# A change to a kernel

A Trainium2 kernel in raw Bass. Each change is traced through the code before it is run; then its result is given, and at the end why.

## The inputs

The reference program's inputs, by name, type and shape:

~~~text
x: float32 [64, 64, 256]
cond_1024: float32 [64, 256]
mask_Bx1x1xS_ff0: float32 [64, 1, 1, 64]
L0_cond_c_attn_w: float32 [256, 768]
L0_cond_c_attn_b: float32 [768]
L0_cond_c_proj_w: float32 [256, 256]
L0_cond_c_proj_b: float32 [256]
L0_cond_uk_w: float32 [256, 256]
L0_cond_uk_b: float32 [256]
L0_cond_uv_w: float32 [256, 256]
L0_cond_uv_b: float32 [256]
L0_attn_Wq: float32 [256, 256]
L0_attn_bq: float32 [256]
L0_attn_Wk: float32 [256, 256]
L0_attn_bk: float32 [256]
L0_attn_Wv: float32 [256, 256]
L0_attn_bv: float32 [256]
L0_attn_gamma: float32 [256]
L0_attn_beta: float32 [256]
L0_cond2_Wx: float32 [256, 1024]
L0_cond2_Wh: float32 [256, 1024]
L0_cond2_b: float32 [1024]
L0_ffn_w_gate: float32 [704, 256]
L0_ffn_w_up: float32 [704, 256]
L0_ffn_w_down: float32 [256, 704]
~~~

## The kernel

This version passes the check below. Parts that the changes do not touch are left out, as marked.

~~~python
from contextlib import ExitStack
import concourse.bass as bass
from concourse import mybir
from concourse.alu_op_type import AluOpType as ALU
F32 = mybir.dt.float32
F16 = mybir.dt.float16
BF16 = mybir.dt.bfloat16
ACT = mybir.ActivationFunctionType
AX = mybir.AxisListType
B = 64
S = 64
D = 256
H = 16
HD = D // H
FF = 704
BLK = 16
P = 128
C = D // P
NT = B * S // P
KEYS = S + 1
SLOT = 32
O_SLOTS = 3 * H // 4
# ... lines 23 to 28 left out
W_A = 32.0
# ... lines 30 to 33 left out
SCORE = W_A * W_A * HD ** 0.5
# ... lines 35 to 45 left out
class Tile:
    def __init__(self, loop, b):
        self.loop, self.b, self.parity = loop, b, b % 2
    def number(self):
        return self.b if self.loop is None else self.loop * 2 + self.b
    def pair(self):
        return self.b // 2 if self.loop is None else self.loop + self.b // 2
    def count(self, nth=1, per=1, back=0):
        c = per * (self.b - back) + nth
        return c if self.loop is None else self.loop * (2 * per) + c
    def pair_count(self, back=0):
        c = 16 * (self.b // 2 - back + 1)
        return c if self.loop is None else self.loop * 16 + c
def after(eng, sem, value):
    if isinstance(value, int) and value <= 0:
        return
    eng.wait_ge(sem, value)
# ... lines 63 to 77 left out
class Fp4:
    STEPS = 6
    SCALED = 4
    def __init__(self, sb, name, n, room=None, small=None):
# ... lines 82 to 87 left out
    def round(self, dve, src, n, work, count, magnet_ready, ready_count, steps=range(1, STEPS + 1)):
# ... lines 89 to 91 left out
        run = {
            1: lambda: dve.tensor_reduce(self.amax[:, 0:nb], src, AX.X, ALU.max, apply_absolute_value=True),
            2: lambda: dve.tensor_scalar(self.scale[:, 0:nb], self.amax[:, 0:nb], 1.0 / 6.0, 1e-12, ALU.mult, ALU.max),
            3: lambda: dve.reciprocal(self.inverse[:, 0:nb], self.scale[:, 0:nb]),
            4: lambda: dve.scalar_tensor_tensor(out=blocks(self.value, n), in0=src, scalar=NUDGE,
                                                in1=spread(self.inverse, n), op0=ALU.mult, op1=ALU.mult),
            5: lambda: dve.scalar_tensor_tensor(out=v, in0=mag, scalar=1.25 * MAGIC, in1=v, op0=ALU.max, op1=ALU.subtract),
            6: lambda: dve.scalar_tensor_tensor(out=v, in0=mag, scalar=1.25 * MAGIC, in1=v, op0=ALU.max, op1=ALU.subtract),
# ... lines 100 to 109 left out
def program(nc, ctx, inp, out):
    (x, cond, mask, attn_w, attn_b, proj_w, proj_b, uk_w, uk_b, uv_w, uv_b, wq, bq, wk, bk, wv, bv,
     gamma, beta, lstm_wx, lstm_wh, lstm_b, w_gate, w_up, w_down) = inp
    def sb(name, shape, dt=F32):
        return ctx.enter_context(nc.sbuf_tensor(name, shape, dt))
    def sem(name):
        return ctx.enter_context(nc.semaphore(name))
    pair01 = ctx.enter_context(nc.psum_tensor("bank01", [P, 2 * 512], F32))
    bank2 = ctx.enter_context(nc.psum_tensor("bank2", [P, 512], F32))
    bank = [pair01[:, 0:512], pair01[:, 512:1024], bank2[:, :]]
    wide = ctx.enter_context(nc.psum_tensor("bank345", [P, 3 * 512], F32))
    bank += [wide[:, 512 * i:512 * i + 512] for i in range(3)]
    pair67 = ctx.enter_context(nc.psum_tensor("bank67", [P, 2 * 512], F32))
    bank += [pair67[:, 0:512], pair67[:, 512:1024]]
    o_ps5 = bank[5][:, 0:2 * (HD + 1) * O_SLOTS].rearrange("p (h m n) -> p h m n", m=2, n=HD + 1)
    o_ps1 = bank[1][:, 512 - 2 * (HD + 1) * (H - O_SLOTS):512].rearrange("p (h m n) -> p h m n", m=2, n=HD + 1)
    x_tiles = x.rearrange("b s d -> (b s) d").rearrange("(n p) d -> n p d", p=P)
    mask_rows = mask.rearrange("b u v s -> b (u v s)")
    x1_dram = nc.dram_tensor("x1_rows", (B * S, D), F32, kind="Internal").ap()
    x1_tiles = x1_dram.rearrange("(n p) d -> n p d", p=P)
    x1_steps = x1_dram.rearrange("(b s) d -> s b d", s=S)
    out_steps = out.rearrange("b s d -> s b d")
    bias_dram = nc.dram_tensor("bias_rows", (3, 3 * D + 3 * D + G4), BF16, kind="Internal").ap()
    vimg_dram = nc.dram_tensor("image_values", (B, 2 * H * SLOT), F16, kind="Internal").ap()
    ident = sb("ident", [P, P])
    ident16 = sb("ident16", [P, P], F16)
    head_mask = sb("head_mask", [P, P])
    head_col = sb("head_col", [P, P // HD])
    causal = sb("causal", [P, KEYS])
    ones_bf = sb("ones_bf", [96, P], BF16)
    neg_half = sb("neg_half", [P, 1])
    eps_ln = sb("eps_ln", [P, 1])
    x1T16 = [sb(f"x1T16_{i}", [P, C, B, S], F16) for i in range(2)]
    x1T_room = [t[:, :, :, :].rearrange("p c b s -> p (c b s)").bitcast(F32) for t in x1T16]
    bias_cols = sb("bias_cols", [P, BIAS_C])
    bias_part = sb("bias_part", [P, 3, BIAS_C], BF16)
    bias_rows = sb("bias_rows_sb", [96, 6 * D], BF16)
    bias_bf = {"attn": bias_rows[:, 0:3 * D], "proj": bias_rows[:, 3 * D:4 * D], "kv2": bias_rows[:, 4 * D:6 * D],
               "lstm": sb("lstm_b_bf", [96, 2, 4, P], BF16)}
    attn16 = sb("attn16", [P, 2, C, 3 * D], F16)
    proj16 = sb("proj16", [P, 2, C, D], F16)
    lin16 = sb("lin16", [P, 2, C, 3 * D], F16)
    wx16 = sb("wx16", [P, 2, C, G4], F16)
    wh16 = sb("wh16", [P, 2, C, G4], F16)
    gu16 = sb("gu16", [P, 2, C, 2 * FF], F16)
    dn16 = sb("dn16", [P, 2, FFC, D], F16)
    img_wT = sb("img_wT", [P, C, 2 * D])
    img_b = sb("img_b", [B, 2 * D])
    cond_sb = sb("cond_sb", [B, D])
    condT = sb("condT", [P, C, B])
    img_rows = sb("img_rows", [B, 2 * D])
    kimg16 = sb("kimg16", [B, H, 4, HD], F16)
    vimg16 = sb("vimg16", [B, 2, H, SLOT], F16)
    kimgT = sb("kimgT", [P, H // 2, B], F16)
    gamma_sb = sb("gamma_sb", [P, D])
    beta_sb = sb("beta_sb", [P, D])
    bq_sb = sb("bq_sb", [P, C])
    x_in = sb("x_in", [P, 2, D])
    xT16 = sb("xT16", [P, 2, D], F16)
    qk16 = sb("qk16", [P, 2 * H, 4, HD], F16)
    qT = sb("qT", [P, H // 2, P], F16)
    kT = sb("kT", [P, H // 2, 2, KEYS], F16)
    v16 = sb("v16", [KEYS, 2, 2, 2, H, SLOT], F16)
    mask_in = sb("mask_in", [P, 2, S])
    add_mask = sb("add_mask", [P, KEYS])
    prob = sb("prob", [P, H, KEYS])
# ... lines 176 to 182 stand in the diff
    y_rows = sb("y_rows", [P, D])
    yT16 = sb("yT16", [P, 2, D], F16)
    q2T = sb("q2T", [P, C, P])
    k2 = sb("k2", [P, D])
    v2 = sb("v2", [P, C, P + 2])
    kv_bd = sb("kv_bd", [P, 2, C, P + P // HD])
    den = sb("den", [P, H])
    den_rec = sb("den_rec", [P, H])
    ctx_rows = sb("ctx_rows", [P, D])
    res_rows = sb("res_rows", [P, D])
    stats = sb("stats", [P, 6])
    mean_var = sb("mean_var", [P, 2])
    var_eps = sb("var_eps", [P, 1])
    rstd = sb("rstd", [P, 1])
    z_rows = sb("z_rows", [P, D])
    zg_rows = sb("zg_rows", [P, D])
    x_res = sb("x_res", [P, D])
    xb_rows = sb("xb_rows", [P, D])
    x1_rows = sb("x1_rows_sb", [P, D])
    sig = sb("sig", [P, 6 * B])
    tan_g = sb("tan_g", [P, 2 * B])
    cell = sb("cell", [P, 2 * B])
    fc = sb("fc", [P, 2 * B])
    ig = sb("ig", [P, 2 * B])
    warm = sb("warm", [P, 1])
    tan_c = [bank[e][:, 6 * B:8 * B] for e in range(2)]
    h_rows = sb("h_rows", [P, 2, 2, P])
    h16 = sb("h16", [P, 2, C, B], F16)
    fp4_x = Fp4(sb, "x", D, small=(bank[2][:, 0:D // BLK], bank[2][:, D // BLK:2 * D // BLK]))
    fp4_h = Fp4(sb, "h", FF, small=(wide[:, 2 * FF:2 * FF + FF // BLK], wide[:, 2 * FF + FF // BLK:2 * FF + 2 * FF // BLK]))
    xq = sb("xq", [P, D])
    xqT16 = sb("xqT16", [P, 2, D], F16)
    hqT16 = sb("hqT16", [P, 2, FFC, P], F16)
    ffn_room = sb("ffn_room", [P, 3 * FFC * D])
    at = 0
    ffn = []
    for n in (FF, FF, FF, FF, FFC * P, 2 * D, 2 * D):
        ffn.append(ffn_room[:, at:at + n])
        at += n
    gate_sig, silu, up_rows, hid, hq = ffn[0:5]
    x1_res, out_rows = [a.rearrange("p (q d) -> p q d", q=2) for a in ffn[5:7]]
    fp4_w = {k: Fp4(sb, f"w_{k}", FFC * D, (ffn_room[:, FFC * D * i:FFC * D * (i + 1)],
                                            hqT16[:, :, :, :].rearrange("p a k n -> p (a k n)").bitcast(BF16)))
             for i, k in enumerate(FP4_JOBS)}
    names = """ident_zero v16_zero consts_pool consts_dve w_ps w_hi w_done bias_work bias_stored split_hi scaled_w ffn_ps ffn_hi ffn_done
        cond_ps img_ps img_work kimg_ps vimg_ready vimg_stored setup_done quant_w
        xT_ps xT_hi xT_lo qkv_ps qk_hi qk_split v_hi v_lo qT_ps kT_ps qT_sb kT_sb kimg_in
        mask_ready scores_ps masked max_ready shifted probs p_hi p_lo pT_ps pv_ps
        o_copied o_sums o_added o_norm onT_ps onT_hi onT_lo y_ps y_sb yT_ps yT_hi yT_lo q2_ps q2_sb kv2_ps k2_sb v2_sb
        kv_ps kv_masked ctx_ps den_ready den_inv ctx_div resid stats_ready mean_ready var_ready
        rstd_ready z_ready zg_ready xb_ready x1_ready x1_ps x1T_hi x1T_lo x1_stored
        gates_ps sig_if sig_o tanh_g i_g cell_ready tanh_c h_ready h_hi h_lo
        hT_ps magnet_w magnet_x magnet_h up_sb quant_x xq_ready xq_ps xqT_hi xqT_lo gate_ps up_ps gate_sig_ready gate_done hid_ready
        quant_h hq_ready hq_ps hqT_hi hqT_lo down_ps out_ready""".split()
    s = {name: sem(name) for name in names}
    x_loaded = [sem(f"x_loaded{i}") for i in range(2)]
    mask_loaded = [sem(f"mask_loaded{i}") for i in range(2)]
    vimg_loaded = [sem(f"vimg_loaded{i}") for i in range(2)]
    xres_loaded = sem("xres_loaded")
    pT_sb = [sem(f"pT_sb{g}") for g in range(4)]
    x1_loaded = [sem(f"x1_loaded{i}") for i in range(2)]
    out_stored = [sem(f"out_stored{i}") for i in range(2)]
    w_loaded = {k: sem(f"w_loaded_{k}") for k in ("img_b",) +
                ("attn", "proj", "wx", "wh", "wq", "wk", "wv", "uk", "uv", "gate", "up", "down", "small", "cond", "bias_cols",
                 "bias")}
    block = ctx.enter_context(nc.Block())
# ... lines 249 to 316 left out
    FFN_AT = {(NT - 2, "outer"): range(0, 2), (NT - 2, "heads"): range(2, 4), (NT - 1, "outer"): range(4, 6),
# ... lines 318 to 320 left out
    def x1_part(eng, t, part):
        src = bank[2][:, D:2 * D].rearrange("p (c n) -> p c n", c=C)
        dst = [x1T16[i][:, :, bass.ds(t.number() * 2, 2), :].rearrange("p c b s -> p c (b s)") for i in range(part + 1)]
        if part == 0:
            last = eng.copy(dst[0], src)
        else:
            last = eng.tensor_tensor(dst[1], src, dst[0], ALU.subtract)
        last.then_inc(s["x1T_lo" if part else "x1T_hi"], 1)
    def mask_count(t):
        c = 32 * (t.b // 2 + 1)
        return c if t.loop is None else t.loop * 32 + c
# ... lines 332 to 334 left out
    def probs_copy(eng, copy, t, g):
        eng.wait_ge(s["pT_ps"], t.count(g + 1, 4))
        after(eng, s["pv_ps"], t.count(g - 1, 4))
        copy(pT[:, g % 2, :, :, :].rearrange("k a r n -> k (a r n)"), bank[3 + g % 2].bitcast(F16)[0:KEYS, :])\
            .then_inc(pT_sb[g], 1)
    def lo_part(dve, dst, src, factor, high):
        return dve.scalar_tensor_tensor(out=dst, in0=src, scalar=factor, in1=high, op0=ALU.mult, op1=ALU.subtract)
# ... lines 342 to 346 left out
    def _(sp):
# ... lines 348 to 388 left out
        def step(tiles):
            t1, _, t3, _, t5 = tiles
            if t1:
                q = t1.parity
                after(sp, s["xT_ps"], t1.count(back=2))
                if t1.loop is not None or t1.b > 0:
                    sp.dma_start(x_in[:, q, :], x_tiles[t1.number()]).then_inc(x_loaded[q], 16)
                after(sp, s["mask_ready"], t1.count(back=2))
                for b in range(2):
                    row = mask_rows[t1.number() * 2 + b]
                    sp.dma_start(mask_in[64 * b:64 * b + 64, q, :], row.partition_broadcast(S)).then_inc(mask_loaded[q], 16)
# ... lines 400 to 402 left out
                    sp.wait_ge(s["vimg_stored"], 16)
                after(sp, s["pv_ps"], t1.count(4, 4, back=2))
                sp.dma_start(v16[S:KEYS, q].rearrange("k b t h c -> k b (t h c)"),
                             vimg_dram[bass.ds(t1.number() * 2, 2), :].rearrange("(o b) n -> o b n", o=1))\
                    .then_inc(vimg_loaded[q], 16)
                if t1.loop is None and t1.b == 0:
                    late_loads()
            if t3:
                after(sp, s["xb_ready"], t3.count(back=1))
                sp.dma_start(x_res[:, :], x_tiles[t3.number()]).then_inc(xres_loaded, 16)
            if t5:
                sp.wait_ge(s["x1_ready"], t5.count())
                sp.dma_start(x1_tiles[t5.number()], x1_rows[:, :]).then_inc(s["x1_stored"], 16)
        pipeline(sp, 5, step, first=10)
        sp.wait_ge(s["x1_stored"], 16 * NT)
        def step(tiles):
            _, _, _, t = tiles
            if t:
                q = t.parity
                after(sp, s["out_ready"], t.count(back=2))
                if t.loop is None and t.b == 0:
                    sp.wait_ge(s["ffn_done"], len(ffn_plan))
                for e in range(2):
                    sp.dma_start(x1_res[64 * e:64 * e + 64, q, :], x1_steps[t.number() * 2 + e]).then_inc(x1_loaded[q], 16)
                after(sp, s["out_ready"], t.count())
                for e in range(2):
                    sp.dma_start(out_steps[t.number() * 2 + e], out_rows[64 * e:64 * e + 64, q, :]).then_inc(out_stored[q], 16)
        pipeline(sp, 4, step, first=6)
        for q in range(2):
            sp.wait_ge(out_stored[q], 16 * NT)
    @block.gpsimd
    def _(pool):
        pool.memset(ident[:, :], 0.0).then_inc(s["ident_zero"], 1)
        pool.wait_ge(s["ident_zero"], 1)
        pool.affine_select(out=ident[:, :], in_=ident[:, :], compare_op=ALU.not_equal, fill=1.0, base=0,
                           pattern=[[-1, P]], channel_multiplier=1).then_inc(s["consts_pool"], 1)
        pool.memset(head_mask[:, :], 1.0)
        pool.memset(head_col[:, :], 1.0)
        pool.memset(causal[:, :], 0.0)
        pool.memset(ones_bf[:, :], 1.0)
        pool.memset(neg_half[:, :], -0.5)
        pool.memset(eps_ln[:, :], EPS_LN).then_inc(s["ident_zero"], 1)
        pool.wait_ge(s["ident_zero"], 2)
        hm = head_mask[:, :].rearrange("p (h d) -> p h d", d=HD)
        pool.affine_select(out=hm, in_=hm, compare_op=ALU.is_ge, fill=0.0, base=0,
                           pattern=[[-HD, P // HD], [0, HD]], channel_multiplier=1)
        pool.affine_select(out=head_col[:, :], in_=head_col[:, :], compare_op=ALU.is_ge, fill=0.0, base=0,
                           pattern=[[-HD, P // HD]], channel_multiplier=1)
        c = causal[0:S, 0:S]
        pool.affine_select(out=c, in_=c, compare_op=ALU.is_ge, fill=MASK_OUT * SCORE, base=0,
                           pattern=[[-1, S]], channel_multiplier=1).then_inc(s["ident_zero"], 1)
        pool.wait_ge(s["ident_zero"], 3)
        pool.affine_select(out=hm, in_=hm, compare_op=ALU.is_ge, fill=0.0, base=HD - 1,
                           pattern=[[HD, P // HD], [0, HD]], channel_multiplier=-1)
        pool.affine_select(out=head_col[:, :], in_=head_col[:, :], compare_op=ALU.is_ge, fill=0.0, base=HD - 1,
                           pattern=[[HD, P // HD]], channel_multiplier=-1).then_inc(s["consts_pool"], 1)
        pool.wait_ge(s["setup_done"], 1)
        def shift(t, e):
            r = slice(8 * e, 8 * e + 8)
            pool.wait_ge(s["max_ready"], t.count(e + 1, 2))
            pool.tensor_tensor(prob[:, r, :], prob[:, r, :], row_max[:, r, None].to_broadcast([P, 8, KEYS]),
                               ALU.subtract).then_inc(s["shifted"], 1)
        def probs_lo(t, e):
            r = slice(8 * e, 8 * e + 8)
            pool.wait_ge(s["p_hi"], t.count(e + 1, 2))
# ... lines 468 to 473 stand in the diff
                pool.wait_ge(s["zg_ready"], t5.count())
                pool.wait_ge(s["xb_ready"], t5.count())
# ... lines 476 to 489 stand in the diff
                pool.tensor_tensor(xb_rows[:, :], x_res[:, :], beta_sb[:, :], ALU.add).then_inc(s["xb_ready"], 1)
                if t4.loop is None and t4.b in SCALE_AT:
                    k = SCALE_AT[t4.b]
                    f, n = FP4_JOBS.index(k), N_FP4[k]
                    pool.wait_ge(s["quant_w"], Fp4.STEPS * (f + 1))
                    pool.tensor_tensor(blocks(fp4_w[k].value, n), blocks(fp4_w[k].value, n), spread(fp4_w[k].scale, n),
                                       ALU.mult).then_inc(s["scaled_w"], 1)
                pool.wait_ge(s["ctx_div"], t4.count())
                pool.wait_ge(s["y_sb"], t4.count())
                after(pool, s["z_ready"], t4.count(back=1))
                pool.tensor_tensor(res_rows[:, :], ctx_rows[:, :], y_rows[:, :], ALU.add).then_inc(s["resid"], 1)
                pool.wait_ge(s["mean_ready"], t4.count())
# ... lines 502 to 509 stand in the diff
            if t4:
                pool.wait_ge(s["quant_h"], t4.count(Fp4.STEPS, Fp4.STEPS))
                after(pool, s["hq_ps"], t4.count(back=1))
                pool.tensor_tensor(blocks(hq, FF), blocks(fp4_h.value, FF), spread(fp4_h.scale, FF),
                                   ALU.mult).then_inc(s["hq_ready"], 1)
            if t2:
                pool.wait_ge(s["quant_x"], t2.count(Fp4.STEPS, Fp4.STEPS))
                after(pool, s["xq_ps"], t2.count(back=1))
                pool.tensor_tensor(blocks(xq, D), blocks(fp4_x.value, D), spread(fp4_x.scale, D),
                                   ALU.mult).then_inc(s["xq_ready"], 1)
        pipeline(pool, 4, step)
    @block.tensor
    def _(pe):
        pe.wait_ge(s["consts_pool"], 1)
        pe.wait_ge(w_loaded["cond"], 16)
        for c in range(C):
            last = pe.transpose(bank[6][:, B * c:B * c + B], cond_sb[:, P * c:P * c + P], ident[0:B, 0:B])
        last.then_inc(s["cond_ps"], 1)
        ps_units = [p for p in plan if p[3] is not None]
        for k, u, i, i_ps in ps_units:
            loaded(pe, k)
            if i_ps >= len(SETUP_BANKS):
                pe.wait_ge(s["w_done"], ps_units[i_ps - len(SETUP_BANKS)][2] + 1)
            for dst, src in u[0](bank[SETUP_BANKS[i_ps % len(SETUP_BANKS)]]):
                p = src.shape[0]
                last = pe.transpose(dst, src, ident[0:p, 0:p])
            last.then_inc(s["w_ps"], 1)
            if k == "uv":
                pe.wait_ge(s["w_done"], i + 1)
                pe.wait_ge(s["img_work"], 1)
                for c in range(C):
                    last = pe.matmul(bank[7][0:B, :], condT[:, c, :], img_wT[:, c, :], start=c == 0, stop=c == C - 1)
                last.then_inc(s["img_ps"], 1)
            if k == "wv":
                pe.wait_ge(s["img_work"], 6)
                pe.wait_ge(s["consts_dve"], 2)
                k16 = kimg16[:, :, :, :].rearrange("b (g e) r d -> b g (e r d)", e=2)
                dst = bank[6].bitcast(F16)
                for g in range(H // 2):
                    last = pe.transpose(dst[:, B * g:B * g + B], k16[:, g, :], ident16[0:B, 0:B])
                last.then_inc(s["kimg_ps"], 1)
        def product(dst, lhs, rhs, first):
            for c in range(C):
                for a, b in parts3:
                    last = pe.matmul(dst, lhs(a, c), rhs(b, c), start=first and c == 0 and a == b,
                                     stop=c == C - 1 and (a, b) == parts3[-1], skip_group_check=True)
            return last
        def bias(dst, name, lo, hi):
            pe.matmul(dst, ones_bf[:, :], bias_bf[name][:, lo:hi], start=True, stop=False, skip_group_check=True)
        def x_transpose(t):
            pe.wait_ge(x_loaded[t.parity], t.pair_count())
            after(pe, s["masked"], t.count(2, 2, back=1))
            for c in range(C):
                last = pe.transpose(bank[0][:, P * c:P * c + P], x_in[:, t.parity, P * c:P * c + P], ident[:, :])
            last.then_inc(s["xT_ps"], 1)
        def qkv(t):
            pe.wait_ge(s["xT_lo"], t.count())
            if t.loop is None and t.b == 0:
                pe.wait_ge(s["consts_pool"], 2)
                pe.wait_ge(w_loaded["bias"], 16 * 6)
                pe.wait_ge(s["setup_done"], 1)
            after(pe, s["x1T_lo"], t.count(back=5))
            lhs = lambda a, c: xT16[:, a, P * c:P * c + P]
            for dst, lo, hi in ((bank[2], 0, 2 * D), (bank[1][:, 0:D], 2 * D, 3 * D)):
                if lo:
# ... lines 575 to 578 left out
        def qk_transpose(t):
            rows = qk16[:, :, :, :].rearrange("p (g e) r d -> p g (e r d)", e=2)
            for dst, g0, done in ((bank[0], 0, "qT_ps"), (bank[2], H // 2, "kT_ps")):
                pe.wait_ge(s["qk_split"], t.count(2 if g0 else 1, 2))
                for g in range(H // 2):
                    last = pe.transpose(dst.bitcast(F16)[:, P * g:P * g + P], rows[:, g0 + g, :], ident16[:, :])
                last.then_inc(s[done], 1)
        def scores_ready(t, e):
            if e == 0:
                pe.wait_ge(s["qT_sb"], t.count())
                pe.wait_ge(s["kT_sb"], t.count())
                pe.wait_ge(s["kimg_in"], t.count())
                pe.wait_ge(s["v_lo"], t.count())
            else:
                pe.wait_ge(s["masked"], t.count(1, 2))
        def scores(t, e):
            for g in range(4):
                for b in range(2):
                    for side in range(2):
                        r, q = slice(64 * side, 64 * side + 64), slice(64 * b, 64 * b + 64)
                        last = pe.matmul(bank[side][q, KEYS * g:KEYS * g + KEYS], qT[r, 4 * e + g, q],
                                         kT[r, 4 * e + g, b, :], start=True, stop=True, skip_group_check=True)
            last.then_inc(s["scores_ps"], 1)
        def probs_transpose(t, g):
# ... lines 603 to 608 left out
            for part in range(2):
                for r in range(4):
                    last = pe.transpose(dst[0:KEYS, P * (4 * part + r):P * (4 * part + r) + P],
                                        p16[:, part, 4 * g + r, :], ident16[:, :])
            last.then_inc(s["pT_ps"], 1)
        def attend(t, g):
            pe.wait_ge(pT_sb[g], t.count())
            if g == 0:
                pe.wait_ge(s["v_lo"], t.count())
                pe.wait_ge(vimg_loaded[t.parity], t.pair_count())
                after(pe, s["o_norm"], t.count(back=1))
            for r in range(4):
                head = 2 * (4 * (g // 2) + r) + g % 2
                slot = (head, head, H // 2 + r, r)[g]
                dst = o_ps1 if g == 3 else o_ps5
                for a, n in ((0, 2), (1, 1)):
                    for b in range(2):
                        q = slice(64 * b, 64 * b + 64)
                        out = dst[q, slot, 0:n, :]
                        last = pe.matmul(out if n == 2 else out[:, 0, :], pT[:, g % 2, a, r, q],
                                         v16[:, t.parity, b, 0:n, head, 0:HD + 1] if n == 2
                                         else v16[:, t.parity, b, 0, head, 0:HD + 1],
# ... lines 631 to 689 left out
        def lstm_products(t, e):
            at = t.number() * 2 + e
# ... lines 692 to 706 left out
        def step(tiles):
            t1, t2, t3, t4, t5 = tiles
# ... lines 709 to 729 left out
            ffn_transpose(t4, "heads")
# ... lines 731 to 745 left out
            if t5:
                if not t4:
                    ffn_transpose(t5, "end")
# ... lines 749 to 751 left out
                if not t1:
                    pe.wait_ge(s["x1T_lo"], t5.count(back=1))
                rows_transpose(t5, bank[2][:, D:2 * D], x1_rows, "x1_ready", "x1_ps")
# ... lines 755 to 779 left out
        def h_transpose(t, e):
            pe.wait_ge(s["h_ready"], t.count(e + 1, 2))
            pe.transpose(bank[e][:, 0:P], h_rows[:, t.parity, e, :], ident[:, :]).then_inc(s["hT_ps"], 1)
# ... lines 783 to 829 left out
    def _(act):
# ... lines 831 to 851 left out
        def exp(t, e):
            act.wait_ge(s["shifted"], t.count(e + 1, 2))
            r = slice(8 * e, 8 * e + 8)
            act.activation(prob[:, r, :], prob[:, r, :], ACT.Exp, scale=1.0 / SCORE).then_inc(s["probs"], 1)
# ... lines 856 to 865 left out
        def step(tiles):
            t1, t2, t3, t4, t5 = tiles
            if t3:
# ... lines 869 to 871 left out
                if t2:
                    act.wait_ge(s["masked"], t2.count(2, 2))
                act.copy(o_sum[:, O_SLOTS:H, :], o_ps1[:, :, 1, 0:HD]).then_inc(s["o_copied"], 1)
# ... lines 875 to 895 left out
            if t1:
                hi(t1, qk16[:, :, 0, :], bank[2].rearrange("p (h d) -> p h d", d=HD), "qkv_ps", "qk_hi", "kT_ps")
            if t2:
                probs_hi(t2, 1)
            if t1:
                after(act, s["pv_ps"], t1.count(4, 4, back=2))
                for b in range(2):
                    last = act.copy(v16[0:S, t1.parity, b, 0, :, 0:HD],
# ... lines 904 to 908 left out
            if t1:
                act.wait_ge(s["qT_ps"], t1.count())
                after(act, s["scores_ps"], t1.count(2, 2, back=1))
# ... lines 912 to 914 left out
            ffn_hi(t4, "heads", "ctx", "mean")
# ... lines 916 to 922 left out
            if t5:
                if not t4:
                    ffn_hi(t5, "end")
                act.wait_ge(s["x1_ps"], t5.count())
                x1_part(act, t5, 0)
# ... lines 928 to 975 left out
    def _(dve):
# ... lines 977 to 981 left out
        dve.memset(qk16[:, :, 3, :], 0.0)
        dve.memset(v2[:, :, P:P + 2], 1.0)
        dve.memset(cell[:, :], 0.0)
        dve.memset(add_mask[:, S:KEYS], 0.0)
# ... lines 986 to 990 left out
        dve.memset(v16[0:S, :, :, 0, :, HD:HD + 1], W_A)
# ... lines 992 to 997 left out
        def image_rows():
# ... lines 999 to 1002 left out
            dve.tensor_tensor(img_rows[:, :], bank[7][0:B, :], img_b[:, :], ALU.add).then_inc(work, 1)
            dve.wait_ge(work, 2)
            dve.tensor_scalar(kimg16[:, :, 0, :], rows_of(0), W_A, None, ALU.mult)
            dve.tensor_scalar(kimg16[:, :, 2, :], rows_of(0), W_A, None, ALU.mult).then_inc(work, 1)
            dve.tensor_scalar(vimg16[:, 0, :, 0:HD], rows_of(1), W_A, None, ALU.mult).then_inc(work, 1)
            dve.wait_ge(work, 4)
            dve.scalar_tensor_tensor(out=kimg16[:, :, 1, :], in0=rows_of(0), scalar=W_A, in1=kimg16[:, :, 0, :],
                                     op0=ALU.mult, op1=ALU.subtract).then_inc(work, 1)
            dve.scalar_tensor_tensor(out=vimg16[:, 1, :, 0:HD], in0=rows_of(1), scalar=W_A, in1=vimg16[:, 0, :, 0:HD],
                                     op0=ALU.mult, op1=ALU.subtract).then_inc(work, 1)
# ... lines 1013 to 1015 left out
            dve.tensor_tensor(h16[:, 1, :, :], condT[:, :, :], h16[:, 0, :, :], ALU.subtract).then_inc(s["h_lo"], 1)
# ... lines 1017 to 1019 left out
        for (name, n, _), factor in zip(BIASES, (W_A, W_P, W_L, W_L, 1.0)):
            last = dve.tensor_scalar(bias_cols[:, at:at + n], bias_cols[:, at:at + n], factor, None, ALU.mult)
            at += n
        last.then_inc(work, 1)
        for i in range(3):
# ... lines 1025 to 1027 left out
            dve.tensor_tensor(bias_cols[:, :], bias_cols[:, :], bias_part[:, i, :], ALU.subtract).then_inc(work, 1)
# ... lines 1029 to 1031 left out
        for k, u, i, i_ps in plan:
# ... lines 1033 to 1042 left out
            if k == "wv":
                dve.wait_ge(s["kimg_ps"], 1)
                dve.tensor_copy(kimgT[:, :, :],
                                bank[6].bitcast(F16)[:, 0:H // 2 * B].rearrange("p (g b) -> p g b", b=B))
        dve.wait_ge(s["w_done"], len(plan))
        dve.wait_ge(s["consts_pool"], 2)
        dve.tensor_copy(causal[S:P, :], causal[0:S, :]).then_inc(s["v16_zero"], 1)
        dve.wait_ge(s["v16_zero"], 2)
        dve.wait_ge(w_loaded["small"], 16 * 3)
        dve.engine_nop().then_inc(s["setup_done"], 1)
        def weight_round(k, steps):
            f, n = FP4_JOBS.index(k), N_FP4[k]
            if 1 in steps:
                loaded(dve, k)
            fp4_w[k].round(dve, raw_of[k][:, 0:n], n, s["quant_w"], lambda j: f * Fp4.STEPS + j, s["magnet_w"], f + 1, steps)
        def split_lo(k, dst, n):
            dve.wait_ge(s["split_hi"], n)
            dve.tensor_tensor(dst[:, 1], raw(k, C, G4), dst[:, 0], ALU.subtract)
        chores = {(0, 0): [lambda: weight_round("down", [1, 2, 3])],
                  (1, 0): [lambda: split_lo("wx", wx16, 1), lambda: weight_round("down", [4])],
                  (2, 0): [lambda: split_lo("wh", wh16, 2), lambda: weight_round("down", [5])],
                  (3, 0): [lambda: weight_round("down", [6]), lambda: weight_round("gate", [1])],
                  (4, 0): [lambda: weight_round("gate", [2, 3, 4])],
                  (5, 0): [lambda: weight_round("gate", [5, 6])],
                  (6, 0): [lambda: weight_round("up", [1, 2, 3])],
                  (7, 0): [lambda: weight_round("up", [4])],
                  (8, 0): [lambda: weight_round("up", [5, 6])]}
        def chore(t, half):
            if t and t.loop is None:
                for do in chores.get((t.b, half), []):
                    do()
        def lo(t, dst, src, high, ready, done):
            dve.wait_ge(s[ready], t.count())
            dve.tensor_tensor(dst, src, high, ALU.subtract).then_inc(s[done], 1)
        def masked(t, e):
            if e == 0:
                dve.wait_ge(s["mask_ready"], t.count())
            dve.wait_ge(s["scores_ps"], t.count(e + 1, 2))
            after(dve, s["p_lo"], t.count(e + 1, 2, back=1))
            for side in range(2):
                at = 8 * e + 4 * side
                last = dve.tensor_tensor(prob[:, at:at + 4, :],
                                         bank[side][:, 0:4 * KEYS].rearrange("p (r k) -> p r k", k=KEYS),
                                         add_mask[:, None, :].to_broadcast([P, 4, KEYS]), ALU.add)
            last.then_inc(s["masked"], 1)
        def maxima(t, e):
            dve.wait_ge(s["masked"], t.count(e + 1, 2))
            after(dve, s["shifted"], t.count(e + 1, 2, back=1))
            dve.tensor_reduce(row_max[:, 8 * e:8 * e + 8], prob[:, 8 * e:8 * e + 8, :], AX.X, ALU.max)\
                .then_inc(s["max_ready"], 1)
        def ffn_lo(t4, place):
            for i in ffn_units(t4, place):
                dve.wait_ge(s["ffn_hi"], i + 1)
                _, ps, high, dst, factor = ffn_plan[i]
                lo_part(dve, dst, ps(bank[FFN_BANKS[i % len(FFN_BANKS)]]), factor, high).then_inc(s["ffn_done"], 1)
        def step(tiles):
            t1, t2, t3, t4, t5 = tiles
            ctx_ps = bank[7][:, 0:C * (P + P // HD)].rearrange("p (m n) -> p m n", m=C)
            if t1:
                after(dve, s["qkv_ps"], t1.count(back=1))
                lo(t1, xT16[:, 1, :], bank[0][:, 0:D], xT16[:, 0, :], "xT_hi", "xT_lo")
            if t3:
                dve.wait_ge(s["o_copied"], t3.count())
                after(dve, s["o_norm"], t3.count(back=1))
                for h0, ps in ((0, o_ps5), (O_SLOTS, o_ps1)):
                    last = dve.reciprocal(o_rec[:, h0:h0 + ps.shape[1]], ps[:, :, 0, HD])
                last.then_inc(s["o_sums"], 1)
                for h0, ps in ((0, o_ps5), (O_SLOTS, o_ps1)):
# ... lines 1111 to 1121 stand in the diff
                after(dve, s["onT_ps"], t3.count(back=1))
                h = H // 2
                dve.tensor_tensor(o_rows[:, 0:h, :], o_sum[:, 0:h, :], o_rec[:, 0:h, None].to_broadcast([P, h, HD]), ALU.mult)
                for e in range(2):
                    r = slice(h + 4 * e, h + 4 * e + 4)
                    last = dve.tensor_tensor(o_rows[:, h:H, :].rearrange("p (r e) d -> p e r d", e=2)[:, e], o_sum[:, r, :],
                                             o_rec[:, r, None].to_broadcast([P, 4, HD]), ALU.mult)
                last.then_inc(s["o_norm"], 1)
            chore(t1, 0)
            if t1:
                dve.wait_ge(s["qk_hi"], t1.count())
                heads = bank[2].rearrange("p (h d) -> p h d", d=HD)
# ... lines 1134 to 1140 stand in the diff
                    ps = bank[7 - b][:, 0:C * (P + 2)].rearrange("p (m n) -> p m n", m=C)
                    dve.tensor_tensor(kv_bd[:, b, :, 0:P], ps[:, :, 0:P], head_mask[:, None, :].to_broadcast([P, C, P]), ALU.mult)
                    last = dve.tensor_tensor(kv_bd[:, b, :, P:], ps[:, :, P:P + 1].to_broadcast([P, C, P // HD]),
# ... lines 1144 to 1149 stand in the diff
                    last = dve.tensor_tensor(v16[0:S, t1.parity, b, 1, :, 0:HD],
# ... lines 1151 to 1156 stand in the diff
                    .then_inc(s["den_ready"], 1)
            if t1:
                dve.wait_ge(s["kT_ps"], t1.count())
                after(dve, s["scores_ps"], t1.count(2, 2, back=1))
                dve.tensor_copy(kT[:, :, :, 0:S], bank[2].bitcast(F16).rearrange("p (g b n) -> p g b n", b=2, n=S))\
                    .then_inc(s["kT_sb"], 1)
            if t4:
                dve.wait_ge(s["den_ready"], t4.count())
                dve.reciprocal(den_rec[:, :], den[:, :]).then_inc(s["den_inv"], 1)
                dve.wait_ge(s["den_inv"], t4.count())
                after(dve, s["resid"], t4.count(back=1))
                for m in range(C):
                    r = den_rec[:, 8 * m:8 * m + 8, None].to_broadcast([P, 8, HD])
                    last = dve.tensor_tensor(ctx_rows[:, P * m:P * m + P].rearrange("p (h d) -> p h d", d=HD),
                                             ctx_ps[:, m, 0:P].rearrange("p (h d) -> p h d", d=HD), r, ALU.mult)
                last.then_inc(s["ctx_div"], 1)
                ffn_lo(t4, "ctx")
            if t3:
                lo(t3, onT16[:, 1, :], bank[6][:, 0:D], onT16[:, 0, :], "onT_hi", "onT_lo")
            ffn_lo(t4, "heads")
            if t2:
                probs_copy(dve, dve.tensor_copy, t2, 2)
            if t1:
                masked(t1, 0)
            if t2:
                probs_copy(dve, dve.tensor_copy, t2, 3)
            if t4:
                dve.wait_ge(s["resid"], t4.count())
                dve.bn_stats(stats[:, :], res_rows[:, :]).then_inc(s["stats_ready"], 1)
                dve.wait_ge(s["stats_ready"], t4.count())
                after(dve, s["var_ready"], t4.count(back=1))
            if t1:
                maxima(t1, 0)
            if t4:
                dve.bn_aggr(mean_var[:, :], stats[:, :]).then_inc(s["mean_ready"], 1)
                ffn_lo(t4, "mean")
            if t3:
# ... lines 1194 to 1204 stand in the diff
                if not t4:
                    ffn_lo(t5, "end")
                dve.wait_ge(s["x1T_hi"], t5.count())
                x1_part(dve, t5, 1)
            chore(t1, 1)
        pipeline(dve, 5, step, first=10)
        dve.memset(hq[:, FF:], 0.0)
        def lstm_cell(t, e):
            n = t.count(e + 1, 2)
            dve.wait_ge(s["sig_if"], n)
            dve.tensor_tensor(fc[:, :], sig[:, 2 * B:4 * B], cell[:, :], ALU.mult)
            dve.wait_ge(s["tanh_g"], n)
            dve.tensor_tensor(ig[:, :], sig[:, 0:2 * B], tan_g[:, :], ALU.mult).then_inc(s["i_g"], 1)
            dve.wait_ge(s["i_g"], n)
            dve.tensor_tensor(cell[:, :], fc[:, :], ig[:, :], ALU.add).then_inc(s["cell_ready"], 1)
        def lstm_h(t, e):
            n = t.count(e + 1, 2)
            dve.wait_ge(s["sig_o"], n)
            dve.wait_ge(s["tanh_c"], n)
            dve.tensor_tensor(h_rows[:, t.parity, e, :], sig[:, 4 * B:6 * B], tan_c[e], ALU.mult).then_inc(s["h_ready"], 1)
        def lstm_lo(t, e):
            dve.wait_ge(s["h_hi"], t.count(e + 2, 2))
            dve.tensor_tensor(h16[:, 1, :, :].rearrange("p c b -> p (c b)"), bank[e][:, 0:P],
                              h16[:, 0, :, :].rearrange("p c b -> p (c b)"), ALU.subtract).then_inc(s["h_lo"], 1)
        K = Fp4.STEPS
        def quant_h(t, steps):
            fp4_h.round(dve, hid[:, :], FF, s["quant_h"], lambda k: t.count(k, K), s["magnet_h"], t.count(), steps)
        def quant_x(t, steps):
            fp4_x.round(dve, h_rows[:, t.parity, :, :].rearrange("p e u -> p (e u)"), D, s["quant_x"], lambda k: t.count(k, K), s["magnet_x"], t.count(), steps)
        def store_rows(t):
            q = t.parity
            dve.wait_ge(s["down_ps"], t.count())
            dve.wait_ge(x1_loaded[q], mask_count(t))
            after(dve, out_stored[q], out_count(t))
            dve.scalar_tensor_tensor(out=out_rows[:, q, :], in0=pair67[:, FFC * P:FFC * P + D], scalar=1.0 / W_D,
                                     in1=x1_res[:, q, :], op0=ALU.mult, op1=ALU.add).then_inc(s["out_ready"], 1)
        def step(tiles):
            t1, t2, t3, t4, t5 = tiles
            if t1:
                lstm_cell(t1, 0)
            if t5:
                store_rows(t5)
            if t1:
                lstm_h(t1, 0)
            if t4:
                quant_h(t4, [5, 6])
            if t2:
                dve.wait_ge(s["h_ready"], t2.count(2, 2))
                after(dve, s["xq_ready"], t2.count(back=1))
                quant_x(t2, range(1, 5))
            if t1:
                lstm_lo(t1, 0)
            if t3:
                dve.wait_ge(s["gate_sig_ready"], t3.count())
                dve.scalar_tensor_tensor(out=silu[:, :], in0=wide[:, 0:FF], scalar=1.0 / W_G, in1=gate_sig[:, :],
                                         op0=ALU.mult, op1=ALU.mult).then_inc(s["gate_done"], 1)
            if t2:
                quant_x(t2, [5])
            if t1:
                lstm_cell(t1, 1)
            if t2:
                quant_x(t2, [6])
            if t1:
                lstm_h(t1, 1)
            if t4:
                dve.wait_ge(s["hqT_hi"], t4.count())
                dve.tensor_tensor(hqT16[:, 1, :, :], pair67[:, 0:FFC * P].rearrange("p (k n) -> p k n", n=P),
                                  hqT16[:, 0, :, :], ALU.subtract).then_inc(s["hqT_lo"], 1)
            if t3:
                dve.wait_ge(s["up_ps"], t3.count())
                dve.wait_ge(s["gate_done"], t3.count())
                dve.scalar_tensor_tensor(out=hid[:, :], in0=wide[:, FF:2 * FF], scalar=1.0 / W_G, in1=silu[:, :],
                                         op0=ALU.mult, op1=ALU.mult).then_inc(s["hid_ready"], 1)
# ... lines 1278 to 1283 left out
            if t2:
                dve.wait_ge(s["xqT_hi"], t2.count())
                dve.tensor_tensor(by_chunk(xqT16[:, 1, :]), by_half(bank[2][:, D:2 * D]), by_chunk(xqT16[:, 0, :]),
                                  ALU.subtract).then_inc(s["xqT_lo"], 1)
# ... lines 1288 to 1290 left out
def kernel(**inputs):
# ... lines 1292 to 1300 left out
    out = nc.dram_tensor("out", (B, S, D), F32, kind="ExternalOutput").ap()
    build(nc, args, out)
    return run_bass_kernel_spmd(nc, [arrays], core_ids=[0]).results[0]["out"]
~~~

## The check

Each version is built for the chip and then run in the instruction-level simulator with its race detector on. The run must end, and the outputs must be finite and agree with the reference within bounds. A version can fail by a data race, a semaphore race, a deadlock, NaN or inf, wrong values, a read of memory that it has not written, or a refusal by the build. The simulator fills memory that was never written with NaN and refuses most reads of bytes that still belong to an earlier tile.

## Change 1, to the kernel above

~~~diff
--- before.py
+++ after.py
@@ -176,7 +176,7 @@
     row_max = sb("row_max", [P, H])
     p16 = sb("p16", [P, 2, H, KEYS], F16)
     pT = sb("pT", [KEYS, 2, 2, 4, P], F16)
-    o_rec = sb("o_rec", [P, H])
+    o_rec = bank[5][:, 512 - H:512]
     o_sum = sb("o_sum", [P, H, HD])
     o_rows = sb("o_rows", [P, H, HD])
     onT16 = sb("onT16", [P, 2, D], F16)
@@ -468,6 +468,14 @@
             pool.tensor_tensor(p16[:, 1, r, :], prob[:, r, :], p16[:, 0, r, :], ALU.subtract).then_inc(s["p_lo"], 1)
         def step(tiles):
             t1, t2, _, t4, t5 = tiles
+            if t2:
+                shift(t2, 1)
+                probs_lo(t2, 0)
+                probs_lo(t2, 1)
+            if t1:
+                after(pool, s["scores_ps"], t1.count(2, 2, back=1))
+                pool.tensor_copy(kT[:, :, :, S:KEYS].rearrange("p h b o -> p h (b o)"),
+                                 kimgT[:, :, bass.ds(t1.number() * 2, 2)]).then_inc(s["kimg_in"], 1)
             if t5:
                 pool.wait_ge(s["z_ready"], t5.count())
                 pool.tensor_tensor(zg_rows[:, :], z_rows[:, :], gamma_sb[:, :], ALU.mult).then_inc(s["zg_ready"], 1)
@@ -476,14 +484,6 @@
                 after(pool, s["x1_ps"], t5.count(back=1))
                 after(pool, s["x1_stored"], t5.count(per=16, nth=16, back=1))
                 pool.tensor_tensor(x1_rows[:, :], zg_rows[:, :], xb_rows[:, :], ALU.add).then_inc(s["x1_ready"], 1)
-            if t2:
-                shift(t2, 1)
-                probs_lo(t2, 0)
-                probs_lo(t2, 1)
-            if t1:
-                after(pool, s["scores_ps"], t1.count(2, 2, back=1))
-                pool.tensor_copy(kT[:, :, :, S:KEYS].rearrange("p h b o -> p h (b o)"),
-                                 kimgT[:, :, bass.ds(t1.number() * 2, 2)]).then_inc(s["kimg_in"], 1)
             if t4:
                 pool.wait_ge(xres_loaded, t4.count(per=16, nth=16))
                 after(pool, s["x1_ready"], t4.count(back=1))
@@ -502,8 +502,14 @@
                 pool.tensor_tensor(var_eps[:, :], mean_var[:, 1:2], eps_ln[:, :], ALU.add).then_inc(s["var_ready"], 1)
                 pool.wait_ge(s["var_ready"], t4.count())
                 pool.tensor_tensor(rstd[:, :], var_eps[:, :], neg_half[:, :], ALU.pow).then_inc(s["rstd_ready"], 1)
+            if t4:
+                pool.wait_ge(s["rstd_ready"], t4.count())
+                after(pool, s["zg_ready"], t4.count(back=1))
             if t1:
                 shift(t1, 0)
+            if t4:
+                pool.tensor_scalar(z_rows[:, :], res_rows[:, :], mean_var[:, 0:1], rstd[:, 0:1], ALU.subtract, ALU.mult)\
+                    .then_inc(s["z_ready"], 1)
         pipeline(pool, 5, step, first=10)
         def step(tiles):
             _, t2, _, t4 = tiles
@@ -1111,11 +1117,6 @@
                     r = slice(h0, h0 + ps.shape[1])
                     last = dve.tensor_tensor(o_sum[:, r, :], ps[:, :, 0, 0:HD], o_sum[:, r, :], ALU.add)
                 last.then_inc(s["o_added"], 1)
-            if t1:
-                dve.wait_ge(mask_loaded[t1.parity], mask_count(t1))
-                after(dve, s["masked"], t1.count(2, 2, back=1))
-                dve.scalar_tensor_tensor(out=add_mask[:, 0:S], in0=mask_in[:, t1.parity, :], scalar=SCORE,
-                                         in1=causal[:, 0:S], op0=ALU.mult, op1=ALU.add).then_inc(s["mask_ready"], 1)
             if t3:
                 dve.wait_ge(s["o_sums"], t3.count())
                 dve.wait_ge(s["o_added"], t3.count())
@@ -1134,7 +1135,7 @@
                 for h0, lo_at, hi_at in ((0, 2, 1), (H, 1, 2)):
                     r = slice(h0, h0 + H)
                     dve.tensor_tensor(qk16[:, r, lo_at, :], heads[:, r, :], qk16[:, r, 0, :], ALU.subtract)
-                    dve.tensor_copy(qk16[:, r, hi_at, :], qk16[:, r, 0, :]).then_inc(s["qk_split"], 1)
+                    dve.tensor_copy(qk16[:, r, hi_at, :], heads[:, r, :]).then_inc(s["qk_split"], 1)
             if t4:
                 dve.wait_ge(s["kv_ps"], t4.count())
                 for b in range(2):
@@ -1144,6 +1145,11 @@
                                              head_col[:, None, :].to_broadcast([P, C, P // HD]), ALU.mult)
                 last.then_inc(s["kv_masked"], 1)
                 ffn_lo(t4, "outer")
+            if t5:
+                dve.wait_ge(s["rstd_ready"], t5.count())
+                after(dve, s["zg_ready"], t5.count(back=1))
+                dve.tensor_scalar(z_rows[:, :], res_rows[:, :], mean_var[:, 0:1], rstd[:, 0:1], ALU.subtract, ALU.mult)\
+                    .then_inc(s["z_ready"], 1)
             if t1:
                 dve.wait_ge(s["v_hi"], t1.count())
                 for b in range(2):
@@ -1151,6 +1157,11 @@
                                              bank[1][64 * b:64 * b + 64, 0:D].rearrange("p (h d) -> p h d", d=HD),
                                              v16[0:S, t1.parity, b, 0, :, 0:HD], ALU.subtract)
                 last.then_inc(s["v_lo"], 1)
+            if t1:
+                dve.wait_ge(mask_loaded[t1.parity], mask_count(t1))
+                after(dve, s["masked"], t1.count(2, 2, back=1))
+                dve.scalar_tensor_tensor(out=add_mask[:, 0:S], in0=mask_in[:, t1.parity, :], scalar=SCORE,
+                                         in1=causal[:, 0:S], op0=ALU.mult, op1=ALU.add).then_inc(s["mask_ready"], 1)
             if t4:
                 dve.wait_ge(s["ctx_ps"], t4.count())
                 dve.tensor_scalar(den[:, :].rearrange("p (m h) -> p m h", m=C), ctx_ps[:, :, P:], EPS_DENOM, None, ALU.max)\
@@ -1194,11 +1205,6 @@
                 lo(t3, yT16[:, 1, :], bank[6][:, D:2 * D], yT16[:, 0, :], "yT_hi", "yT_lo")
             if t1:
                 masked(t1, 1)
-            if t4:
-                dve.wait_ge(s["rstd_ready"], t4.count())
-                after(dve, s["zg_ready"], t4.count(back=1))
-                dve.tensor_scalar(z_rows[:, :], res_rows[:, :], mean_var[:, 0:1], rstd[:, 0:1], ALU.subtract, ALU.mult)\
-                    .then_inc(s["z_ready"], 1)
             if t1:
                 maxima(t1, 1)
             if t5:
~~~

### Trace

1. The hunks, in order.
   - `o_rec` moves from its own SBUF tensor to `bank[5][:, 512 - H:512]`, which is PSUM bank 5, columns 496 to 511.
   - Pool: `shift(t2, 1)`, both `probs_lo` calls and the `kimg_in` copy move ahead of the `t5` block (buffers `prob`, `p16`, `kT`).
   - Pool: `t4` gains waits on `rstd_ready` and `zg_ready`. After `shift(t1, 0)` it gains a `tensor_scalar` writing `z_rows`, which increments `z_ready`.
   - Vector: the `add_mask` / `mask_ready` block leaves its place before the `o_rows` products.
   - Vector: the `hi_at` copy now reads `heads` (bank 2) instead of `qk16[:, r, 0, :]`.
   - Vector: a `z_rows` `tensor_scalar` for `t5` appears after `ffn_lo(t4, "outer")`, incrementing `z_ready`.
   - Vector: the mask block reappears after `v_lo`.
   - Vector: the old `t4` `z_rows` block is removed.

2. `o_rec` in bank 5. `o_ps5` covers `2 * (HD + 1) * O_SLOTS` = 2 * 17 * 12 = 408 columns, so 496 to 511 do not overlap it. The dtype is fp32, so the 4-byte write rule holds. The writer is `dve.reciprocal(o_rec[:, ...], ps[:, :, 0, HD])`, with one PSUM input. The readers multiply `o_sum` (SBUF) by `o_rec`, again one PSUM tensor input, which the Trainium skill's PSUM page permits. GpSimd never names `o_rec`.

3. Can another engine be in bank 5 at that time? The Scalar copies of the o banks finish before `dve.wait_ge(s["o_copied"], t3.count())`. The next tile's matmuls come after `after(pe, s["o_norm"], t.count(back=1))`. That increment is on the last reader of `o_rec`, so the new reads lie inside the window that `attend` already respects. The first read follows `dve.wait_ge(s["o_sums"], t3.count())`, so the bytes are written. The values of `FFN_BANKS` and `SETUP_BANKS` are in lines left out; nothing printed puts another user in bank 5 in this window.

4. The `hi_at` copy. Slot 0 is made by `hi(t1, qk16[:, :, 0, :], bank[2]...)`. Does the fresh fp32 to fp16 conversion give the same number? It converts the same source to the same dtype; the body of `hi` is left out, but the `lo_at` line subtracts slot 0 from `heads` unscaled, so no factor is involved. The read comes after `dve.wait_ge(s["qk_hi"], t1.count())`, and the tensor engine overwrites bank 2 only after `qk_split` reaches its second count, which this very copy raises. For the first half, `qT_ps` goes to bank 0, a different bank. This closes.

5. The mask move. The users are `masked(t1, 0)`, which waits `mask_ready` and stands later in the vector step, and the loader, which waits `mask_ready` with `back=2`. The `mask_loaded` wait and the `masked` back=1 wait travel with the block. Nothing between its old and new places waits on this tile's `mask_ready` in the printed lines; the first half of `scores` waits `qT_sb`, `kT_sb`, `kimg_in` and `v_lo`. No cycle appears.

6. The Pool reorder. `shift(t2, 1)` waits `max_ready` of count 2 for the tile that was `t1` in the previous step. `maxima(t1, 1)` of that step raises it, and it no longer stands behind the `t4` `z_rows` block. `probs_lo` needs `p_hi` from the Scalar engine. The `zg` work merely comes later, and its consumers are the x1 transposes at the end of the step and the store of `x1_rows`. No circular wait is visible in the printed lines.

7. The two `z_rows` writers. Does one replace the other? Tile 0 is `t4` in step 3. Pool computes `rstd`, waits `rstd_ready` >= 1, does `shift(t1, 0)`, then writes `z_rows` and raises `z_ready` to 1. In step 4 tile 0 is `t5`. The vector engine waits `rstd_ready` >= 1; `after(dve, s["zg_ready"], t5.count(back=1))` has value 0 and returns at once. It then writes `z_rows` again and raises `z_ready` a second time. Both writers exist for every tile.

8. What orders the reader against the second writer? Pool in step 4 runs `pool.wait_ge(s["z_ready"], t5.count())`, value 1, then reads `z_rows` into `zg_rows`. Pool's own increment from step 3 meets this wait, so Pool need not wait for the vector write. In the other direction, the vector write waits only for `zg_ready` of the previous tile, not tile 0. `zg_ready` = 1 is awaited by no vector instruction before that write. The vector write of `z_rows` and the Pool read of `z_rows` for tile 0 are therefore unordered on the printed semaphores.

9. The first pair of accesses may be worse: Pool's write at the end of step 3 against the vector write in step 4. `rstd_ready` is raised before Pool's write, so it gives no order. Could a roundabout chain order them, from Pool's later `shifted` through the Scalar engine to `qk_hi`? The Scalar lines that would decide this are left out. Even if that chain holds, it orders only the two writes; the `zg` read of step 8 comes after Pool's `shift(t2, 1)` and stays unordered.

10. A middle trip, tile n (counting from 0), step n + 4. `z_ready` may already hold n + 1 increments before the vector engine's write for tile n, because each earlier tile contributes two. Pool's wait for n + 1 can be met without the vector engine's increment for tile n. Further, Pool's `res_rows` write for the next tile waits `z_ready` with `back=1`, so it may overwrite `res_rows` while the vector copy of `z` still reads it. `rstd` and `mean_var` are exposed in the same way: Pool's `rstd` write is not held by the vector `z`. The last tile behaves alike in the drain steps.

11. Is the Pool `tensor_scalar` itself legal? Its operands `res_rows`, `mean_var`, `rstd` and `z_rows` are all SBUF, so GpSimd touches no PSUM. Its read of `rstd` comes after a wait on `rstd_ready`, which suits the skill's GPSIMD page on the cores not being ordered by program order. Its `mean_var` was covered by `mean_ready`.

12. Weighing. The moves of `o_rec`, the mask and the `hi_at` copy close. The duplicated `z_rows` computation does not: two engines write one buffer per tile, and the consumer's wait is satisfied by the first. Unordered accesses appear at tile 0. Both writers compute the same value for tile 0, so wrong numbers are not what shows first. The forecast is a data race on `z_rows`.

Verdict before the run: it fails with a data race (chance of passing: 3 in 100).

### Result

The version failed with a data race.

~~~text
RaceCondition: Single-core race (core 0)
READ(z_rows) without proper synchronization with prior op WRITE(z_rows) which is DVE instruction #170, but this READ is only synchronized with DVE instructions through #155.
Prior Instruction I-9567 : DVE TensorScalarPtr wait:S[rstd_ready]>=1 out=[dt.float32@z_rows_set:[[256, 128], [1, 256]]] in=[dt.float32@res_rows_set:[[256, 128], [1, 256]], dt.float32@mean_var_set:[[2, 128], [1, 1]], dt.float32@rstd_set:[[1, 128], [1, 1]]] op0=AluOpType.subtract reverse0=False op1=AluOpType.mult reverse1=False apply_transpose=False is_tensor_scalar_addr=False is_scalar_tensor_tensor=False is_tensor_tensor_scan=False negate_second_output=False  update:S[z_ready]++1
Current Instruction I-503 :  PL TensorTensor wait:S[z_ready]>=1 out=[dt.float32@zg_rows_set:[[256, 128], [1, 256]]] in=[dt.float32@z_rows_set:[[256, 128], [1, 256]], dt.float32@gamma_sb_set:[[256, 128], [1, 256]]] op=AluOpType.mult  update:S[zg_ready]++1
~~~

## Trying a fix

Steps 7 and 8 found this. DVE's I-9567, #170, is the second `z_rows` write for tile 0; Pool's I-503 waits `z_ready` >= 1, already met by Pool's own write, so it knows DVE only through #155. One writer per tile must remain.

~~~diff
--- before.py
+++ after.py
@@ -503,12 +503,6 @@
                 pool.wait_ge(s["var_ready"], t4.count())
                 pool.tensor_tensor(rstd[:, :], var_eps[:, :], neg_half[:, :], ALU.pow).then_inc(s["rstd_ready"], 1)
-            if t4:
-                pool.wait_ge(s["rstd_ready"], t4.count())
-                after(pool, s["zg_ready"], t4.count(back=1))
             if t1:
                 shift(t1, 0)
-            if t4:
-                pool.tensor_scalar(z_rows[:, :], res_rows[:, :], mean_var[:, 0:1], rstd[:, 0:1], ALU.subtract, ALU.mult)\
-                    .then_inc(s["z_ready"], 1)
         pipeline(pool, 5, step, first=10)
         def step(tiles):
~~~

With the Pool copy gone, `z_ready` rises once per tile, from the Vector write, so the waits before `zg_rows` and `res_rows` count that write. It waits only on Pool work of the step before, so no cycle appears, and `bn_aggr` follows it on the same engine. The remaining risk is `o_rec` in bank 5: `FFN_BANKS` is not printed, and a late user of that bank could still collide. Chance of passing: 85 in 100.

The patched version passed the check.

The run confirms that one `z_rows` write per tile, on the vector engine, passes, including with `o_rec` in bank 5; the patched version was not run on a chip. The patch cures the fault and adds no wait. It gives up Pool's copy of the operation and keeps the vector write one step later. The `FFN_BANKS` worry rested on left-out lines. No hunk was tested alone.

## Why change 1 failed

The deciding rule comes from the code and the message: a wait by itself covers a write only if it cannot be met before that write is complete. In the kernel before the change, the printed lines give `z_rows` one writer, the vector engine, which also raised `z_ready` once per tile, so Pool's wait could be met only after the write it needed.

On a chip the accesses would be equally unordered. Both writers take the same `res_rows`, `mean_var` and `rstd`, so the rewrite should carry nearly the same values; whether the output would suffer is not run and not settled by the Trainium skill.

The trace in hindsight. Steps 7 and 8 decided it.

Step 10 is false in these three places. "it may overwrite `res_rows` while the vector copy of `z` still reads it": Pool's `res_rows` write also waits `ctx_div` at `t4.count()`, which the vector queue raises after that step's `z_rows` operation. "Pool's `rstd` write is not held by the vector `z`": it follows the wait on `mean_ready`, raised later still. "`rstd` and `mean_var` are exposed in the same way" is false for `mean_var` too: its only printed writer is `dve.bn_aggr`, which stands after the vector `z_rows` operation in the same queue, with the waits on `resid` and `stats_ready` between them, and, through `resid`, after Pool's.

Step 10's doubled `z_ready` count is right; the patched version lacks it. Step 9's write-against-write doubt rests on left-out Scalar lines; the patched version has one writer. The moves of steps 2 to 6 stand in the patched version, which passed, so they hold together as far as the simulator shows.

To carry over. When a change moves an operation to another engine or step, check that the old copy is gone and count the increments per tile on its semaphore; a second producer on that semaphore can let the consumer's wait, if its count is unchanged, pass before the other write.
